# A change to a kernel

A Trainium2 kernel in raw Bass. Each change is traced through the code before it is run; then its result is given, and at the end why.

## The inputs

From the reference program:

~~~python
kernel_name = 'mk_gps_d1_gnn_r8_85d112'
~~~

The reference program's inputs, by name, type and shape:

~~~text
x: float32 [1250, 1024]
src: int32 [40000]
dst: int32 [40000]
L0_gnn_rms_w: float32 [1024]
L0_gnn_W_down: float32 [1024, 256]
L0_gnn_Wl: float32 [256, 256]
L0_gnn_Wr: float32 [256, 256]
L0_gnn_att: float32 [4, 64]
L0_gnn_W_up: float32 [256, 1024]
L0_mix_Wq: float32 [1024, 1024]
L0_mix_bq: float32 [1024]
L0_mix_Wk: float32 [1024, 1024]
L0_mix_bk: float32 [1024]
L0_mix_Wv: float32 [1024, 1024]
L0_mix_bv: float32 [1024]
L0_mix_Wo: float32 [1024, 1024]
L0_mix_bo: float32 [1024]
L0_ffn_gate_w: float32 [512, 1024]
L0_ffn_up_w: float32 [512, 1024]
L0_ffn_down_w: float32 [1024, 512]
L0_ffn_s_in: float32 [1]
L0_ffn_s_in_down: float32 [1]
~~~

## The kernel

This version passes the check below. Parts that the changes do not touch are left out, as marked.

~~~python
from contextlib import ExitStack
import concourse.bass as bass
from concourse import mybir
ALU = mybir.AluOpType
ACT = mybir.ActivationFunctionType
AX = mybir.AxisListType
F32 = mybir.dt.float32
I32 = mybir.dt.int32
BF16 = mybir.dt.bfloat16
I16 = mybir.dt.int16
F32R = mybir.dt.float32r
ds = bass.ds
N, D = 1250, 1024
E = 40000
HID, HEADS = 256, 4
DH = HID // HEADS
FF = 512
P = 128
KC = D // P
C = 125
# ... lines 21 to 25 left out
GP = 4
NPAIR = -(-(NT + NC - 1) // GP) * GP
NG = NPAIR // GP
PB = 3
XW = HID + 2 * HEADS
HALF = HID // 2
UPPER = HALF + 2 * HEADS
LAST_UPPER = 5 * 512 + 2 * HALF
# ... lines 34 to 40 stand in the diff
NJ = (NG - 1) // PERJ
BIG = 1.0e30
PAD_DST = 4000.0
EXPM = 0x7F800000
SLOPE = 0.2
EARLY = [4, 3, 3, 3, 3, 2, 2] + [0] * (NC - 7)
# ... lines 47 to 52 stand in the diff
def x_added(c):
    return 16 * sum(X_ADDS[c % 2:c + 1:2])
def x_load(sp, a, k, c):
    sp.dma_start(k.x_bo[:, c % 2, :], a["x"][C * c:C * c + C, :]).then_inc(k.s_xin[c % 2], 16)
def x_add(nc, k, c, rows, cols=slice(0, D)):
    nc.gpsimd.dma_start(k.x_bo[:, c % 2, cols], rows, accum_op=ALU.add).then_inc(k.s_xadd[c % 2], 16)
def piece_kept(eng, k, p, pieces):
    c, half = pieces[p]
    if c < 2:
        eng.wait_ge(k.s_xadd[c], 16 * (2 + half))
    else:
        eng.wait_ge(k.s_part, 16 * (p - 3))
# ... lines 65 to 72 stand in the diff
    def mark(self, ins):
        self.n += 1
        ins.then_inc(self.sem, 1)
        return self.base + self.n
    def wait(self, value=None):
        self.eng.wait_ge(self.sem, self.base + self.n if value is None else value)
# ... lines 79 to 81 left out
def allocate(nc, ctx):
    k = Tensors()
    def sb(name, shape, dt=F32):
        return ctx.enter_context(nc.sbuf_tensor(name, shape, dt))
    def at(tensor, size):
        return nc.sbuf_base - size
    k.src_list = nc.dram_tensor("src_list", (ROWS, TE), I32, kind="Internal").ap()
    k.dst_list = nc.dram_tensor("dst_list", (ROWS, TE), I32, kind="Internal").ap()
    k.xl_rows = nc.dram_tensor("xl_rows", (N, XW), F32, kind="Internal").ap()
    k.local_rows = nc.dram_tensor("local_rows", (PB * P, TE), BF16, kind="Internal").ap()
    k.chunk_list = nc.dram_tensor("chunk_list", (PB, P), I32, kind="Internal").ap()
    k.edge_rows = nc.dram_tensor("edge_rows", (NG, P, GP * XW), F32, kind="Internal").ap()
    k.phi_rows = nc.dram_tensor("phi_rows", (PANELS, P, N), F32, kind="Internal").ap()
    k.part_rows = nc.dram_tensor("part_rows", (C * NP_CHUNKS, D), F32, kind="Internal").ap()
    k.s_scat = ctx.enter_context(nc.semaphore("s_scat"))
    k.s_rows = ctx.enter_context(nc.semaphore("s_rows"))
    k.s_loc = [ctx.enter_context(nc.semaphore(f"s_loc{i}")) for i in range(2)]
    k.s_raw = [ctx.enter_context(nc.semaphore(f"s_raw{i}")) for i in range(2)]
    k.s_gath = [ctx.enter_context(nc.semaphore(f"s_gath{i}")) for i in range(SLOTS)]
    k.s_next = ctx.enter_context(nc.semaphore("s_next"))
    k.s_own_in = ctx.enter_context(nc.semaphore("s_own_in"))
    k.s_xadd = [ctx.enter_context(nc.semaphore(f"s_xadd{i}")) for i in range(2)]
    k.s_part = ctx.enter_context(nc.semaphore("s_part"))
    k.s_fin = ctx.enter_context(nc.semaphore("s_fin"))
    k.s_phi = [ctx.enter_context(nc.semaphore(f"s_phi{i}")) for i in range(2)]
    k.s_xin = [ctx.enter_context(nc.semaphore(f"s_xin{i}")) for i in range(2)]
    x_at = at(sb("x_all", [P, 2 * KC * N]), 4 * 2 * KC * N)
    k.x_hi = nc.alloc_sbuf_tensor_at("x_hi", [P, KC, N], F32R, offset=x_at)
    k.x_lo = nc.alloc_sbuf_tensor_at("x_lo", [P, KC, N], F32R, offset=x_at + 4 * KC * N)
    k.mix_w = nc.alloc_sbuf_tensor_at("mix_w", [P, KC, D], F32, offset=x_at)
    late_at = x_at + 4 * KC * D
    k.gnn_t = nc.alloc_sbuf_tensor_at("gnn_t", [P, 2, N], F32, offset=late_at)
    late_at += -(-8 * N // 32) * 32
    k.gate_q = nc.alloc_sbuf_tensor_at("gate_q", [P, 2, KC, KC, FF // KC], BF16, offset=late_at)
    late_at += 4 * KC * FF
    k.down_q = nc.alloc_sbuf_tensor_at("down_q", [P, KC, FF // P, P], BF16, offset=late_at)
    late_at += 2 * KC * FF
    k.own_rows = nc.alloc_sbuf_tensor_at("own_rows", [C, NC, HID], F32, offset=late_at)
    assert late_at + 4 * NC * HID <= x_at + 8 * KC * N
# ... lines 121 to 126 left out
    k.run_max = nc.alloc_sbuf_tensor_at("run_max", [P, PB * P, HEADS], F32, offset=k.parts_at + 4 * max_at)
    sum_words = max_at + PB * P * HEADS
    k.sum_at = nc.alloc_sbuf_tensor_at("sum_at", [1, NPAIR, 2], I32, offset=k.parts_at + 4 * sum_words)
    k.sum_row = nc.alloc_sbuf_tensor_at("sum_row", [1, 2, NPAIR], F32, offset=k.parts_at + 4 * (sum_words + 2 * NPAIR))
    assert sum_words + 4 * NPAIR <= NC * 2 * HID + 512
    k.w_peak = nc.alloc_sbuf_tensor_at("w_peak", [P, 512], F32, offset=at(parts, 4 * width) + 4 * NC * 2 * HID)
    seam_at = k.parts_at + 4 * (NC * 2 * HID + 512)
    k.next_keys = nc.alloc_sbuf_tensor_at("next_keys", [P, PB, 2], F32, offset=seam_at)
    k.edge_keys = nc.alloc_sbuf_tensor_at("edge_keys", [P, PB, 2], F32, offset=seam_at + 32)
    k.seam = nc.alloc_sbuf_tensor_at("seam", [P, 4, PB], F32, offset=seam_at + 64)
    k.seam_pen = nc.alloc_sbuf_tensor_at("seam_pen", [P, 3, PB], F32, offset=seam_at + 128)
    k.xr_parts = parts[0:C, 0:NC * 2 * HID].bitcast(F32R).rearrange("p (c s w) -> p c s w", c=NC, s=2)
    k.self_score = sb("self_score", [C, NC, HEADS])
    k.dst_local = sb("dst_local", [P, NPAIR], BF16)
# ... lines 141 to 148 left out
    k.w_amax = sb("w_amax", [P, 3, NJ * WB])
    k.w_scale = sb("w_scale", [P, 4, 3])
    k.bias_qkv = sb("bias_qkv", [P, 3, KC])
    k.part_iota = sb("part_iota", [P, 1])
    k.w_tile = k.score[:, :, :].rearrange("p (a i) h -> p a (i h)", a=3)
# ... lines 154 to 163 stand in the diff
    k.fs = ctx.enter_context(nc.sbuf_tensor("fs", [P, 8], F32))
    k.phi_c = ctx.enter_context(nc.sbuf_tensor("phi_c", [P, 2, KC, C], F32))
    k.x_bo = ctx.enter_context(nc.sbuf_tensor("x_bo", [C, 2, D], F32))
PANEL_ITEMS = [(j, role) for j in range(PANELS) for role in range(3)]
PANEL_NAMES = "L0_mix_Wk", "L0_mix_Wv", "L0_mix_Wq"
def local_load(sp, k, b):
    groups = min(LB, NG - LB * b)
    flat = k.local_rows.rearrange("(a r) t -> a (r t)", a=1)
    for part in ROWS_SPLIT:
        sp.dma_start(k.local_bc[part, b % 2, 0:groups, :].rearrange("p g t -> p (g t)"),
                     flat[:, LB * b * GP * TE:(LB * b + groups) * GP * TE].to_broadcast([part.stop - part.start, groups * GP * TE])
# ... lines 175 to 179 left out
def prepare(nc, a, k):
    ident, ident_b, xr_parts = k.ident, k.ident_b, k.xr_parts
    self_score, src_idx, dst_local, key_t, chunk_row, att_b = k.self_score, k.src_idx, k.dst_local, k.key_t, k.chunk_row, k.att_b
    kv, bias_qkv, part_iota, src_list, dst_list, xl_rows = k.kv, k.bias_qkv, k.part_iota, k.src_list, k.dst_list, k.xl_rows
    local_rows, chunk_list, x_hi, x_lo = k.local_rows, k.chunk_list, k.x_hi, k.x_lo
    with ExitStack() as ctx:
        def S(name, shape, dt=F32):
            return ctx.enter_context(nc.sbuf_tensor(name, shape, dt))
        def ps(name, shape, dt=F32, ctx=ctx):
            return ctx.enter_context(nc.psum_tensor(name, shape, dt))
        def sem(name, ctx=ctx):
            return ctx.enter_context(nc.semaphore(name))
        XB, BATCHES = 7, [(0, 2), (2, 5), (5, NC)]
        rows_at = -(-nc.sbuf_base // 32) * 32
        x_rows = S("x_rows", [C, XB, D])
        k.w_raw = nc.alloc_sbuf_tensor_at("w_raw", [P, 2, KC, P], F32, offset=rows_at)
        k.local_bc = nc.alloc_sbuf_tensor_at("local_bc", [C, 2, LB, GP * TE], BF16, offset=rows_at + 8 * KC * P)
        xl_keep = S("xl_keep", [C, NC, XW])
        wd_at = -(-nc.sbuf_base // 32) * 32
        wd = S("wd", [P, KC, HID])
        wd_lo = nc.alloc_sbuf_tensor_at("wd_lo", [P, KC, HID], F32R, offset=wd_at)
# ... lines 201 to 235 left out
        o.before = S("before", [C, C])
# ... lines 237 to 322 left out
        with nc.Block() as block:
            @block.sync
            def _(sp):
                dst1 = a["dst"].rearrange("(a e) -> a e", a=1)
                def load_x(c):
                    for part in ROWS_SPLIT:
                        sp.dma_start(x_rows[part, c % XB, :], a["x"][C * c:C * c + C, :][part, :]).then_inc(s_x[c], 16)
                load_x(0)
                for part in ROWS_SPLIT:
                    sp.dma_start(o.dst_i[part, :], a["dst"].rearrange("(p t) -> p t", p=C)[part, :]).then_inc(s_dsti, 16)
                for part in (slice(0, 112), slice(112, C - 1)):
                    sp.dma_start(o.next_i[part, :], a["dst"][1:E - EC + 1].rearrange("(p t) -> p t", t=EC)[part, :]).then_inc(s_dsti, 16)
# ... lines 335 to 348 left out
                for i, lst in enumerate((src_list, dst_list)):
                    flat = lst.rearrange("(a r) t -> a (r t)", a=1)
                    sp.dma_start(flat[:, E:ROWS * TE].rearrange("a (n w) -> a n w", w=PAD),
                                 pad_i[:, i:i + 1, :].to_broadcast([1, (ROWS * TE - E) // PAD, PAD])).then_inc(s_list, 16)
# ... lines 353 to 366 left out
                for c in range(NC):
                    sp.wait_ge(s_xlr, c + 1)
                    for part in ROWS_SPLIT:
                        sp.dma_start(xl_rows[C * c:C * c + C, :][part, :], xl_keep[part, c, :]).then_inc(s_store[c % 2], 16)
# ... lines 371 to 375 left out
            def _(pool):
                nc.gpsimd.memset(pad_i[:, 0, :], 0).then_inc(s_pad, 1)
                nc.gpsimd.memset(pad_i[:, 1, :], int(PAD_DST)).then_inc(s_pad, 1)
                nc.gpsimd.memset(xl_keep[:, :, HID + HEADS:XW], 0.0).then_inc(s_pad, 1)
# ... lines 380 to 508 left out
            def _(act):
                for i, name in enumerate(("L0_gnn_rms_w", "L0_mix_bq", "L0_mix_bk", "L0_mix_bv")):
                    act.dma_start(columns[KC * i:KC * (i + 1), :], a[name].rearrange("(k p) -> k p", p=P)).then_inc(s_col_in, 16)
                act.dma_start(att06[:, :], a["L0_gnn_att"].rearrange("(a h) d -> a (h d)", a=1).to_broadcast([P, HID])).then_inc(s_att_in, 16)
# ... lines 513 to 522 left out
                def normalise(c):
                    act.activation(x_rows[:, c % XB, :], x_rows[:, c % XB, :], ACT.Identity, bias=shift[:, c:c + 1],
                                   scale=rstd[:, c:c + 1]).then_inc(s_norm, 1)
                def high_down():
                    act.wait_ge(s_wd, KC)
                    act.activation(wd_hi[:, :, :], wd[:, :, :], ACT.Copy).then_inc(s_wdh, 1)
                def copy_xd(c):
# ... lines 530 to 535 left out
                    act.activation(xd[:, c % 2, :], ps_down[c % 2][0:C, 0:HID], ACT.Copy, scale=rn[:, c:c + 1]).then_inc(s_xd, 1)
# ... lines 537 to 545 left out
                def copy_lr(c):
# ... lines 547 to 551 left out
                    act.activation(xr[:, c % 2, :], ps_lr[0:C, HID:], ACT.Copy).then_inc(s_xlr, 1)
                    act.wait_ge(s_xlr, c + 1)
                    act.activation(xr_parts[:, c, 0, :], xr[:, c % 2, :], ACT.Copy).then_inc(s_hi, 1)
# ... lines 555 to 580 left out
            def _(v):
# ... lines 582 to 627 left out
                with v.If(v.value_load(o.unsorted[0:1, 0:1]) > 0):
# ... lines 629 to 648 left out
                    with v.Fori(0, EC) as t:
# ... lines 650 to 653 left out
                        oq.do(v.scalar_tensor_tensor(out=o.base, in0=o.node_row, scalar=o.dst_f[:, ds(t, 1)], in1=o.base,
                                                    op0=ALU.is_equal, op1=ALU.add))
                    v.tensor_copy(o.pos_i[:, :], o.pos_f).then_inc(s_pos, 1)
                def low_part(c):
                    v.wait_ge(s_xt, c + 1)
                    for h in range(2):
                        part = slice(4 * h, 4 * h + 4), slice(C * c, C * c + C)
                        t = v.tensor_tensor(x_lo[:, part[0], part[1]], ps_t[:, c % 2, h, 0:4 * C].rearrange("p (k n) -> p k n", k=4),
                                            x_hi[:, part[0], part[1]].bitcast(F32), ALU.subtract)
                    t.then_inc(s_lo, 1)
                def tables(c):
# ... lines 665 to 669 left out
                    q.do(v.tensor_reduce(zred[:, :], zsum[:, :].rearrange("p (a b) -> p a b", b=DH), AX.X, ALU.add))
# ... lines 671 to 725 left out
                for kk in range(2):
                    q.do(v.tensor_tensor(att_l[:, :], wlr[:, kk, 0:HID], att06[:, :], ALU.mult))
                    q.do(v.tensor_reduce(wla[:, kk, :], att_l[:, :].rearrange("p (a b) -> p a b", b=DH), AX.X, ALU.add))
# ... lines 729 to 735 left out
                for c in range(5, NC + 4):
# ... lines 737 to 741 left out
                    if c == NC + 2:
                        v.wait_ge(s_lt, 1)
                        q.mark(v.tensor_copy(src_idx[:, :], ps_t[:, 0, 0, 0:PB * P]))
                        q.do(v.tensor_copy(dst_local[:, :], ps_t[:, 1, 0, 0:NPAIR]))
# ... lines 746 to 749 left out
def score(nc, a, k):
# ... lines 751 to 755 left out
    ROLE_K, ROLE_V, ROLE_Q = 0, 1, 2
    ITEMS = PANEL_ITEMS
# ... lines 758 to 764 stand in the diff
    FIRST = [group_of(KC * t) for t in range(NTILE)]
    LOW_AT = [0, 0] + [FIRST[3 * (i - 1)] + 1 for i in range(2, NI)]
    tiles_of = lambda role: [t for t in range(NTILE) if ITEMS[t // 3][1] == role]
    K_TILES, V_TILES, Q_TILES = (tiles_of(r) for r in (ROLE_K, ROLE_V, ROLE_Q))
    E_TILES = sorted(K_TILES + Q_TILES)
# ... lines 770 to 781 left out
    with ExitStack() as ctx:
        def sb(name, shape, dt=F32):
            return ctx.enter_context(nc.sbuf_tensor("score_" + name, shape, dt))
        def ps(name, shape):
            return ctx.enter_context(nc.psum_tensor("score_" + name, shape, F32))
        def sem(name):
# ... lines 788 to 794 stand in the diff
        mask_t = sb("mask_t", [C, 2, GP * TE], F32R)
        w_hi = sb("w_hi", [P, 2, KC, P], F32R)
        w_lo = sb("w_lo", [P, 2, KC, P], F32R)
# ... lines 798 to 808 left out
        s_kept = [sem(f"s_kept{i}") for i in range(GS)]
# ... lines 810 to 828 left out
        with nc.Block() as block:
            @block.sync
            def _(sp):
# ... lines 832 to 835 left out
                def keep(g):
                    sp.wait_ge(s_gath[g % GS], 64 * (g // GS + 1))
                    sp.dma_start(k.edge_rows[g, :, :], gath[:, g % GS, :, :].rearrange("p q d -> p (q d)")).then_inc(s_kept[g % GS], 16)
# ... lines 839 to 854 left out
                load_tile(0)
                load_next_keys()
                for g in range(max(LAST_G, DONE[-1]) + 7):
# ... lines 858 to 864 stand in the diff
                            load_weights(i)
                    for n in range(1, 3 * NJ):
                        if g == 3 * n + 6:
# ... lines 868 to 870 left out
                            keep_phi(t)
                for i in range(2):
                    sp.wait_ge(s_raw[i], 16 * (NI // 2))
# ... lines 874 to 880 stand in the diff
                    if g >= GS:
                        pool.wait_ge(s_z, g - GS + 1)
                        pool.wait_ge(s_free, g - GS + 1)
                        pool.wait_ge(s_kept[g % GS], 16 * (g // GS))
                    for q in range(GP):
                        nc.gpsimd.indirect_dma_start(
                            out=gath[:, g % GS, q, :], out_offset=None, in_=xl_rows,
                            in_offset=bass.IndirectOffsetOnAxis(ap=src_idx[:, g * GP + q:g * GP + q + 1], axis=0)
                        ).then_inc(s_gath[g % GS], 16)
            @block.tensor
            def _(pe):
                chunk_regs = [pe.alloc_register(f"score_chunk{i}") for i in range(2 * GP)]
                def chunks_of(g):
                    regs = chunk_regs[0:min(2 * GP, NPAIR - g * GP)]
                    pe.load(regs, chunk_row[0:1, g * GP:g * GP + len(regs)])
                    return [pe.snap(r, min_val=0, max_val=NC - 1) for r in regs]
                def target_rows(g, cs):
# ... lines 898 to 901 left out
                    for q in range(GP):
                        for part in range(2):
                            m = pe.matmul(ps_x[:, u, q // 2, (q % 2) * HID:(q % 2 + 1) * HID],
                                          mask_t[:, u, q * TE:(q + 1) * TE],
                                          xr_flat[:, ds(cs[q] * (2 * HID) + part * HID, HID)],
                                          start=(part == 0), stop=(part == 1))
                    m.then_inc(s_xr, 1)
                def panel_units(first, last):
                    for m in range(first, last):
# ... lines 911 to 917 left out
                        acc, cols = ps_m[:, t % 3, 0:width], slice(lo, lo + width)
# ... lines 919 to 941 left out
                for g in range(LAST_G + 1):
                    if g < NG:
# ... lines 944 to 953 left out
                    if g + 1 < NG:
                        following = cs[GP:] if g % 2 == 0 else chunks_of(g + 1)
# ... lines 956 to 959 left out
            def _(act):
                def mask(g):
# ... lines 962 to 966 left out
                    act.activation(mask_t[:, g % 2, :], mask_t[:, g % 2, :].bitcast(F32), ACT.Relu, bias=1.0, scale=-1.0
# ... lines 968 to 971 left out
                def high(i):
# ... lines 973 to 975 left out
                    act.activation(w_hi[:, i % 2, :, :], w_raw[:, i % 2, :, :], ACT.Copy).then_inc(s_whi, 1)
# ... lines 977 to 1000 left out
                def rows_copy(n, what, j, i):
                    act.wait_ge(s_t, n + 1)
                    if what == "kv":
                        act.activation(kv[0:64, j, 0:64], ps_t[0:64, 0:64], ACT.Copy)
                        act.activation(kv[64:P, j, 64:P], ps_t[64:P, 64:P], ACT.Copy).then_inc(s_tfree, 1)
# ... lines 1006 to 1008 left out
                    act.activation(dst[:, lo:lo + count, :], ps_t[0:C, 0:count * P].rearrange("p (c f) -> p c f", c=count),
                                   ACT.Copy).then_inc(s_tfree, 1)
# ... lines 1011 to 1028 left out
            def _(v):
                own = Steps(v, s_v)
                def add(g):
# ... lines 1032 to 1035 left out
                    v.wait_ge(s_gath[g % GS], 64 * (g // GS + 1))
                    v.tensor_tensor(zb[:, u, :].rearrange("p (q d) -> p q d", q=GP), gath[:, g % GS, :, 0:HID],
                                    ps_x[:, u, :, :].rearrange("p h (q d) -> p (h q) d", q=2), ALU.add).then_inc(s_z, 1)
                    v.tensor_copy(k.score[:, g * GP:(g + 1) * GP, :], gath[:, g % GS, :, HID:HID + HEADS]).then_inc(s_free, 1)
                def reduce(g):
# ... lines 1041 to 1044 left out
                    part = k.score[:, g * GP:(g + 1) * GP, :]
                    v.wait_ge(s_free, g + 1)
                    v.tensor_tensor(part, part, e16[:, :].rearrange("p (q h) -> p q h", q=GP), ALU.add).then_inc(s_sc, 1)
# ... lines 1048 to 1059 left out
                def seams():
# ... lines 1061 to 1065 left out
                    own.do(v.tensor_tensor(same_next, last, k.next_keys[:, :, 1], ALU.is_equal))
# ... lines 1067 to 1075 left out
                for g in range(max(LAST_G, NG) + 3):
                    if g + 1 < NG:
# ... lines 1078 to 1081 left out
                    if g < NG:
# ... lines 1083 to 1086 left out
                    for n in range(3 * NJ):
                        if g == 3 * n + 4:
                            peak(n)
                            if n == 3 * NJ - 1:
                                v.wait_ge(s_wm, 3 * NJ)
                                own.do(v.tensor_reduce(k.w_scale[:, 1, :], k.w_amax[:, :, :], AX.X, ALU.max))
                v.wait_ge(s_sc, NG)
def maxima(nc, a, k):
    key = k.key_t
    with ExitStack() as ctx:
        def sb(name, shape, dt=F32):
            return ctx.enter_context(nc.sbuf_tensor("max_" + name, shape, dt))
        def ps(name, shape):
            return ctx.enter_context(nc.psum_tensor("max_" + name, shape, F32))
        def sem(name):
            return ctx.enter_context(nc.semaphore("max_" + name))
# ... lines 1103 to 1114 left out
        in_parts = lambda name, n, at: nc.alloc_sbuf_tensor_at("max_" + name, [HEADS, n, R], F32, offset=k.parts_at + 4 * R * at)
# ... lines 1116 to 1163 left out
        with nc.Block() as block:
            @block.sync
            def _(sp):
                for j in range(PANELS):
# ... lines 1168 to 1175 stand in the diff
                nc.gpsimd.iota(k.node_iota[:, :], pattern=[[1, C]], base=0, channel_multiplier=0,
                               allow_small_or_imprecise_dtypes=True).then_inc(s_const, 1)
                nc.gpsimd.memset(k.zeros[:, :], 0.0).then_inc(s_const, 1)
                nc.gpsimd.memset(on[:, 0, 0:1], -BIG).then_inc(s_on0, 1)
                nc.gpsimd.memset(on[:, 1, R - 1:R], -BIG).then_inc(s_on0, 1)
                q.mark(nc.gpsimd.tensor_scalar(real[:, :, :], key[:, :, :], 0.5, None, ALU.is_gt))
# ... lines 1182 to 1247 left out
            def _(act):
                def out_mix(first, last):
                    for i in range(first, last):
                        act.wait_ge(s_mix, i + 1)
                        act.activation(k.mix_w[:, i // 2, i % 2 * 512:(i % 2 + 1) * 512], ps_w[:, i % 2, :], ACT.Copy).then_inc(s_out, 1)
                act.wait_ge(s_same, 1)
                for b in range(PB):
                    act.activation(pen_b[:, b, :, 0:TE - 1], same[:, b, :].unsqueeze(1).to_broadcast([P, HEADS, TE - 1]),
                                   ACT.Copy, bias=-BIG, scale=BIG).then_inc(s_pen, 1)
                act.wait_ge(s_wback, 1)
                act.activation(k.w_scale[:, 0, :], ps_w[:, 1, 0:3], ACT.Copy).then_inc(s_wdone, 1)
                act.wait_ge(s_seam_t, 1)
                act.activation(pen_row[:, :, :].rearrange("p a r -> p (a r)"), ps_r[0:HEADS, :, :].rearrange("p a b -> p (a b)")[:, 0:3 * R],
                               ACT.Copy).then_inc(s_rows, 1)
                act.wait_ge(s_last_t, 1)
                act.activation(last[:, :], ps_r[:, 2, 0:R], ACT.Copy).then_inc(s_last_c, 1)
                out_mix(0, FILL[1])
                act.wait_ge(s_on_t, 1)
                act.activation(back[:, :, :, :], ps_l, ACT.Copy).then_inc(s_back, 1)
# ... lines 1267 to 1274 left out
                act.activation(k.prob[:, :, :], diff, ACT.Exp).then_inc(s_prob, 1)
# ... lines 1276 to 1278 left out
            def _(v):
# ... lines 1280 to 1300 left out
                for i, end in ((0, 0), (1, TE - 1)):
                    q.mark(v.tensor_tensor(edge_pen[:, i, :, :], key[:, :, :], key[:, :, end:end + 1].to_broadcast([P, PB, TE]),
                                           ALU.is_equal))
# ... lines 1304 to 1332 left out
                for b in range(PB):
                    v.wait_ge(s_m_t, b + 1)
                    m = ps_a[:, b, :].rearrange("p (h i) -> p i h", h=HEADS)
                    pairs = slice(b * P, (b + 1) * P)
                    q.mark(v.tensor_tensor(diff[:, pairs, :], k.score[:, pairs, :], m, ALU.subtract))
# ... lines 1338 to 1340 left out
                for b in range(PB):
                    m = ps_a[:, b, :].rearrange("p (h i) -> p i h", h=HEADS)
                    pairs = slice(b * P, (b + 1) * P)
                    q.mark(v.tensor_tensor(k.run_max[:, pairs, :], m,
                                           last[:, pairs].unsqueeze(2).to_broadcast([P, P, HEADS]), ALU.mult))
# ... lines 1346 to 1350 left out
def twos_over_blocks(row, nb):
    return row.rearrange("p (n t) -> p n t", t=2).unsqueeze(2).to_broadcast([row.shape[0], nb, 8, 2])
class PairQuantiser:
    def __init__(self, v, steps, amax, small, work, coarse):
        self.v, self.q, self.amax, self.small, self.work, self.coarse = v, steps, amax, small, work, coarse
        self.nb = 1024 // 16
        self.blocks = lambda ap: ap.rearrange("p (n s) -> p n s", s=16)
    def wide(self, i, j):
        return self.small[:, i, j * self.nb:(j + 1) * self.nb].unsqueeze(2).to_broadcast([P, self.nb, 16])
    def scales(self, kind, sixth):
        v, q = self.v, self.q
        t, inv = self.amax[:, kind, :], self.small[:, 1, :]
        twos = self.scale_twos().rearrange("p (n t) -> p n t", t=2)
        p2 = self.coarse[:, 0:NJ * WB]
# ... lines 1365 to 1367 left out
        q.do(v.tensor_tensor(twos, inv.unsqueeze(2).to_broadcast([P, NJ * WB, 2]), p2.unsqueeze(2).to_broadcast([P, NJ * WB, 2]), ALU.subtract))
        q.do(v.tensor_scalar(t, twos[:, :, 0], 2.0 ** -20, -1.0, ALU.max, ALU.mult))
        q.do(v.reciprocal(inv, t))
    def scale_twos(self):
        return self.small[:, 0, :].bitcast(BF16)
# ... lines 1373 to 1381 left out
    def product(self, out, j):
        scale = self.scale_twos()[:, 2 * j * self.nb:2 * (j + 1) * self.nb]
        return self.v.tensor_tensor(by_twos(out), by_twos(self.coarse), twos_over_blocks(scale, self.nb), ALU.mult)
def aggregate(nc, a, k):
    w_rows = weight_rows(a)
    ident = k.ident
    NW = 3 * NJ
    GS, OS = AGG_SLOTS, 4
    DQ = 2
# ... lines 1391 to 1394 left out
    STEP_AT = [2 + (NG - 9) * p // len(PIECES) + kk // 2 for p, kk in STEPS]
    ENDS_AT = [max(at for at, (q, kk) in zip(STEP_AT, STEPS) if q == p) for p in range(len(PIECES))]
    with ExitStack() as ctx:
        def sb(name, shape, dt=F32):
            return ctx.enter_context(nc.sbuf_tensor("agg_" + name, shape, dt))
        def sem(name):
            return ctx.enter_context(nc.semaphore("agg_" + name))
# ... lines 1402 to 1412 stand in the diff
        o_flat = ps_o.rearrange("p a b -> p (a b)")
# ... lines 1414 to 1420 stand in the diff
        s_extra = sem("s_extra")
        s_agg = sem("s_agg")
        s_phi_o = sem("s_phi_o")
# ... lines 1424 to 1433 left out
        with nc.Block() as block:
            @block.sync
            def _(sp):
                def load_edges(g):
                    sp.wait_ge(s_agg, g - GS + 1)
                    edge_load(sp, k, g)
# ... lines 1440 to 1451 left out
                for g in range(GS, NG):
                    load_edges(g)
                    if g == GS:
                        load_pair(1)
                    if g == GS + 4:
                        load_phi(1)
                    if g == GS + 8:
                        for c in range(2, 7):
                            sp.dma_start(phi_o[:, c - 2, :, :], k.phi_rows[0:3, :, C * c:C * c + C].rearrange("k p n -> p k n")).then_inc(s_phi_o, 16)
                    if g >= GS + 22 and (g - GS - 22) % 6 == 0 and (g - GS - 22) // 6 < 5:
                        part = slice((g - GS - 22) // 3, (g - GS - 22) // 3 + 2)
                        sp.dma_start(k.own_rows[:, part, :], k.xl_rows[C * part.start:C * part.stop, 0:HID].rearrange("(c p) f -> p c f", p=C)
# ... lines 1464 to 1467 left out
                sp.dma_start(k.w_up[:, :, :], a["L0_gnn_W_up"].rearrange("(k p) o -> p k o", p=P)).then_inc(k.s_fin, 16)
                for i, name in enumerate(("L0_ffn_s_in", "L0_ffn_s_in_down")):
                    sp.dma_start(k.fs[:, i:i + 1], a[name].rearrange("(a f) -> a f", a=1).to_broadcast([P, 1])).then_inc(k.s_fin, 16)
# ... lines 1471 to 1478 stand in the diff
                    c, half = PIECES[p]
                    cols = slice(half * 512, (half + 1) * 512)
                    pool.wait_ge(s_piece, p + 1)
                    if c < 2:
                        pool.wait_ge(k.s_xadd[c], 16 * (1 + half))
                        x_add(nc, k, c, piece[:, :], cols)
                    else:
                        nc.gpsimd.dma_start(k.part_rows[C * c:C * c + C, cols], piece[:, :]).then_inc(k.s_part, 16)
                for g in range(NG):
# ... lines 1488 to 1496 left out
            def _(pe):
                for b in range(6):
                    pe.matmul(ps_o[0:C, b, :], zeros[:, 0:C], zeros[:, :], start=True, stop=False, skip_group_check=True)
                sum_regs = [[pe.alloc_register(f"agg_sum{i}_{n}") for n in range(2 * GP)] for i in range(2)]
# ... lines 1501 to 1507 stand in the diff
                    pe.wait_ge(s_weigh, g + 1)
                    pe.wait_ge(s_extra, 2 * g + 2)
                    for q in range(GP):
                        lhs = hot[:, g % OS, q, :]
                        if q == DQ:
                            pe.wait_ge(s_scaled, g + 1)
                        pe.matmul(o_flat[0:C, ds(at[2 * q], HALF)], lhs, gath[:, g % GS, q, 0:HALF],
                                  start=False, stop=False, skip_group_check=True)
                        m = pe.matmul(o_flat[0:C, ds(at[2 * q + 1], UPPER)], lhs, gath[:, g % GS, q, HALF:XW],
# ... lines 1517 to 1539 left out
                for g in range(NG):
# ... lines 1541 to 1546 left out
                    following = places_of(g + 1) if g + 1 < NG else None
                    aggregate_group(g, at)
                    at = following
                pe.wait_ge(s_out, NW)
                pe.wait_ge(s_piece, len(PIECES))
# ... lines 1552 to 1562 stand in the diff
                    if p:
                        piece_kept(act, k, p - 1, PIECES)
                    act.activation(piece[:, :], ps_y, ACT.Copy).then_inc(s_piece, 1)
                def out_tile(n):
                    kind, j = n // 8, n % 8
                    act.wait_ge(s_dense, n + 1)
                    if kind == 2:
                        act.activation(k.down_q[:, j, :, :], ps_w, ACT.Copy).then_inc(s_out, 1)
                    else:
                        src = ps_w.rearrange("p q (i b) -> p q i b", b=2)
                        dst = k.gate_q[:, kind, j, :, :].rearrange("p (b q) i -> p b q i", b=2)
                        act.activation(dst[:, 0, :, :], src[:, :, :, 0], ACT.Copy)
                        act.activation(dst[:, 1, :, :], src[:, :, :, 1], ACT.Copy).then_inc(s_out, 1)
                def size_pair(m):
                    act.wait_ge(s_clip, m + 1)
                    act.activation(coarse[:, :], work[:, :], ACT.Abs, scale=COARSE).then_inc(s_size, 1)
                for g in range(NG + 1):
                    if g < NG:
# ... lines 1581 to 1590 left out
            def _(v):
                own = Steps(v, s_v)
                own.do(v.reciprocal(k.w_scale[:, 3, :], k.w_scale[:, 0, :]))
                own.do(v.tensor_scalar(k.w_scale[:, 1, :], k.w_scale[:, 3, :], 2688.0, None, ALU.mult))
                own.do(v.tensor_scalar(k.w_scale[:, 2, :], k.w_scale[:, 1, :], 1.0 + 2.0 ** -22, None, ALU.mult))
                own.mark(v.reciprocal(k.w_scale[:, 3, :], k.w_scale[:, 1, :]))
# ... lines 1597 to 1611 stand in the diff
                    one_hot(g)
                    m, kind, j = (g - 1) // 6, (g - 1) // 24, (g - 1) // 6 % 4
                    if g == 0:
# ... lines 1615 to 1634 left out
                v.wait_ge(s_agg, NG)
class RowQuantiser:
    def __init__(self, v, steps, amax, small, work, coarse):
        self.v, self.q, self.amax, self.small, self.work, self.coarse = v, steps, amax, small, work, coarse
    def scales(self, x, width):
# ... lines 1640 to 1642 left out
        t, inv = (self.small[0:C, i, 0:nb] for i in (0, 3))
        twos = self.scale_twos(nb).rearrange("p (n t) -> p n t", t=2)
        p2 = self.small[0:C, 1, :].bitcast(BF16)[:, 0:nb]
# ... lines 1646 to 1649 left out
        q.do(v.tensor_tensor(twos, inv.unsqueeze(2).to_broadcast([C, nb, 2]), p2.unsqueeze(2).to_broadcast([C, nb, 2]), ALU.subtract))
        q.do(v.tensor_scalar(t, twos[:, :, 0], 2.0 ** -20, -1.0, ALU.max, ALU.mult))
        q.do(v.reciprocal(inv, t))
    def scale_twos(self, nb):
        return self.small[0:C, 2, :].bitcast(BF16)[:, 0:2 * nb]
    def clipped(self, x, width):
# ... lines 1656 to 1659 left out
        q.do(v.tensor_tensor(blocks(a), blocks(x), self.small[0:C, 3, 0:nb].unsqueeze(2).to_broadcast([C, nb, 16]), ALU.mult))
# ... lines 1661 to 1672 left out
def finish(nc, a, k, out):
    gnn_t, mix_w, ident_b, w_up, fs, phi_c, x_bo = k.gnn_t, k.mix_w, k.ident_b, k.w_up, k.fs, k.phi_c, k.x_bo
    with ExitStack() as ctx:
        def sb(name, shape, dt=F32):
            return ctx.enter_context(nc.sbuf_tensor("fin_" + name, shape, dt))
        def sem(name):
            return ctx.enter_context(nc.semaphore("fin_" + name))
# ... lines 1680 to 1682 left out
        coarse = k.parts[:, 3 * D:3 * D + D // 2].bitcast(BF16)
        x1 = sb("x1", [C, 3, D])
        amax = sb("amax", [C, D // 16])
# ... lines 1686 to 1693 stand in the diff
        xq_t = k.misc[:, D // 2:D // 2 + KC * C // 2].bitcast(BF16).rearrange("p (k n) -> p k n", k=KC)
        hq = sb("hq", [C, FF], BF16)
        hq_t = sb("hq_t", [P, FF // P, C], BF16)
# ... lines 1697 to 1703 left out
        in_prob = k.prob[0:C, :, :].rearrange("p i h -> p (i h)")
# ... lines 1705 to 1714 left out
        ps_th = ps_all[:, 5, 0:256].bitcast(BF16).rearrange("p (k n) -> p k n", k=FF // P)
# ... lines 1716 to 1753 left out
        quant_x = RowQuantiser(nc.vector, None, amax, small, work, coarse)
        quant_h = RowQuantiser(nc.vector, None, hid_amax, hid_small, hid_work[:, 0, :], hid_coarse)
        HEAD = 4
        with nc.Block() as block:
# ... lines 1758 to 1778 left out
            def _(pool):
                pool.wait_ge(k.s_own_in, 16 * 5)
                pool.wait_ge(s_own, 1)
                for c in range(HEAD, NC):
                    pool.wait_ge(s_gnn, c - 1)
                    nc.gpsimd.tensor_tensor(own_part[:, c % 2, :].rearrange("p (h d) -> p h d", h=HEADS),
                                            k.own_rows[:, c, :].rearrange("p (h d) -> p h d", h=HEADS),
                                            node[:, 3, c, :].unsqueeze(2).to_broadcast([C, HEADS, DH]), ALU.mult
# ... lines 1787 to 1915 left out
            def _(act):
                def copy_x(b):
# ... lines 1918 to 1920 left out
                    act.activation(xq_t[:, :, :], ps_tx[:, :, 0:C], ACT.Copy).then_inc(s_xqt, 1)
                def copy_h(b):
# ... lines 1923 to 1925 left out
                    act.activation(hq_t[:, :, :], ps_th[:, 0:FF // P, 0:C], ACT.Copy).then_inc(s_hqt, 1)
                def deviation(c):
# ... lines 1928 to 1930 left out
                    act.activation(std, spread, ACT.Sqrt, bias=eps[:, 0:1], scale=1.0 / D).then_inc(s_root, 1)
                def load_root():
                    act.activation(eps[:, 1:2], eps[:, 0:1], ACT.Sqrt)
                def size_x(c):
                    act.wait_ge(s_clip_x, c + 1)
                    act.activation(coarse[0:C, 0:D], work[0:C, 0:D], ACT.Abs, scale=COARSE).then_inc(s_size_x, 1)
                def size_h(b):
                    act.wait_ge(s_clip_h, b + 1)
                    act.activation(hid_coarse[:, 0:FF], hid_work[:, 0, :], ACT.Abs, scale=COARSE).then_inc(s_size_h, 1)
                def gate(b):
# ... lines 1941 to 1943 left out
                    act.activation(e[:, :], ps_g[0:C, 0, :], ACT.Silu, scale=fs[0:C, 5:6]).then_inc(s_e, 1)
                def result(b):
# ... lines 1946 to 1948 left out
                    act.activation(y[:, b % 2, :], ps_dn[0:C, :, :].rearrange("p a b -> p (a b)"), ACT.Copy,
                                   scale=fs[0:C, 7:8]).then_inc(s_t, 1)
                def normalise(c):
                    act.wait_ge(s_scale, c + 1)
                    act.activation(h, x1[:, c % 3, :], ACT.Identity, bias=shift, scale=rstd).then_inc(s_h, 1)
                def copy_gnn(c):
                    act.wait_ge(s_gt, c + 1)
                    act.activation(k.gnn_t[:, :, c * C:(c + 1) * C], ps_gt.rearrange("p (h n) -> p h n", h=2),
                                   ACT.Copy).then_inc(s_gtc, 1)
                act.activation(tail[:, :], ps_all[0:C, 5, 0:2 * HALF + UPPER], ACT.Copy).then_inc(s_tail, 1)
# ... lines 1959 to 2003 left out
            def _(v):
# ... lines 2005 to 2026 left out
                def node_rows(c):
# ... lines 2028 to 2031 left out
                    scale = node[:, 0, c, :].rearrange("p (a h) -> p a h", a=2).unsqueeze(3).to_broadcast([C, 2, HEADS // 2, DH])
# ... lines 2033 to 2170 left out
~~~

## The check

Each version is built for the chip and then run in the instruction-level simulator with its race detector on. The run must end, and the outputs must be finite and agree with the reference within bounds. A version can fail by a data race, a semaphore race, a deadlock, NaN or inf, wrong values, a read of memory that it has not written, or a refusal by the build. The simulator fills memory that was never written with NaN and refuses most reads of bytes that still belong to an earlier tile. The race detector takes semaphore waits and drains, with what follows from them, as order. Queue order serves between TensorE's matmuls and transposes, except in the row-tile case below; on another engine it does not order a compute instruction's write after an earlier compute instruction's read, whatever the distance. It also counts as data races, when nothing orders them, two engines on one PSUM bank and 32-partition quadrant, reads included; two matmuls from different row tiles of one tiling mode into one bank and quadrant; and two Pool instructions in which different Q7 cores both read or both write the same 16 partitions, the cores being counted from each operand's start partition. A wait on an engine's compute instruction covers its earlier compute instructions. Most reads of SBUF or PSUM bytes last written under another tensor's name are refused, padding included.

## Change 1, to the kernel above

~~~diff
--- before.py
+++ after.py
@@ -34,7 +34,8 @@
 PANELS = D // P
 TILES = [(0, 418), (418, 416), (834, 416)]
 SLOTS = 5
-AGG_SLOTS = 6
+GATH_SLOTS = 5
+AGG_SLOTS = GATH_SLOTS + 1
 LB = 2
 ROWS_SPLIT = slice(0, 112), slice(112, C)
 PERJ = 10
@@ -47,6 +48,8 @@
 NP_CHUNKS = len([n for n in EARLY if n])
 X_ADDS = [1 + (2 if c < 2 else 1 if EARLY[c] else 0) for c in range(NC)]
 WB = 512 // 16
+STAYS = NG - GATH_SLOTS
+ORDER = sorted(range(STAYS, NG), key=lambda g: g % GATH_SLOTS) + list(range(STAYS))
 assert NC * C == N and NJ * PERJ + 1 == NG and NPAIR <= PB * P
 class Tensors:
     pass
@@ -65,8 +68,12 @@
 def bias_rows(a):
     return a["L0_mix_bo"].rearrange("(a f) -> a f", a=1).to_broadcast([C, D])
 def edge_load(sp, k, g):
-    sp.dma_start(k.agg_gath[:, g % AGG_SLOTS, :, :].rearrange("p q d -> p (q d)"), k.edge_rows[g, :, :]
+    sp.dma_start(k.agg_gath[:, g % AGG_SLOTS, :, :].rearrange("p q d -> p (q d)"), k.edge_rows[ORDER[g], :, :]
                  ).then_inc(k.s_load[g % AGG_SLOTS], 16)
+def edges_there(eng, k, g):
+    loads = g // AGG_SLOTS + (g % AGG_SLOTS >= GATH_SLOTS)
+    if loads:
+        eng.wait_ge(k.s_load[g % AGG_SLOTS], 16 * loads)
 class Steps:
     def __init__(self, eng, sem):
         self.eng, self.sem, self.base, self.n = eng, sem, 0, 0
@@ -154,10 +161,13 @@
     return k
 def allocate_late(nc, ctx, k):
     k.s_load = [ctx.enter_context(nc.semaphore(f"s_load{i}")) for i in range(AGG_SLOTS)]
-    k.agg_gath = ctx.enter_context(nc.sbuf_tensor("agg_gath", [P, AGG_SLOTS, GP, XW], F32))
+    late_at = nc.sbuf_base
     k.prob = ctx.enter_context(nc.sbuf_tensor("prob", [P, PB * P, HEADS], F32))
     k.node_iota = ctx.enter_context(nc.sbuf_tensor("node_iota", [P, C], F32))
     k.zeros = ctx.enter_context(nc.sbuf_tensor("zeros", [1, 512], BF16))
+    k.late_pad = ctx.enter_context(nc.sbuf_tensor("late_pad", [P, (k.gath_at - nc.sbuf_base) // 4], F32))
+    assert late_at < k.gath_at == nc.sbuf_base
+    ctx.enter_context(nc.sbuf_tensor("gath_room", [P, AGG_SLOTS, GP, XW], F32))
 def allocate_last(nc, ctx, k):
     k.ps_all = ctx.enter_context(nc.psum_tensor("ps_all", [P, 8, 512], F32))
     k.w_up = ctx.enter_context(nc.sbuf_tensor("w_up", [P, 2, D], F32))
@@ -758,7 +768,7 @@
     NI, NTILE = len(ITEMS), 3 * len(ITEMS)
     GU = NG - 2
     UNITS = [KC * NTILE * g // GU for g in range(GU)] + [KC * NTILE] * 3
-    GS = 5
+    GS = GATH_SLOTS
     def group_of(unit):
         return max(g for g in range(GU) if UNITS[g] <= unit)
     DONE = [group_of(KC * t + KC - 1) for t in range(NTILE)]
@@ -788,7 +798,10 @@
             return ctx.enter_context(nc.semaphore("score_" + name))
         early = sb("early", [P, 8 * KC * P // 4 + 2 * LB * GP * TE // 2])
         w_raw, local_bc = k.w_raw, k.local_bc
-        gath = sb("gath", [P, GS, GP, XW])
+        k.gath_at = nc.sbuf_base
+        sb("gath_room", [P, GS, GP, XW])
+        k.agg_gath = nc.alloc_sbuf_tensor_at("agg_gath", [P, AGG_SLOTS, GP, XW], F32, offset=k.gath_at)
+        gath = k.agg_gath
         zb = sb("zb", [P, 2, GP * HID])
         neg_iota = k.part_iota[0:C, :]
         e16 = sb("e16", [P, GP * HEADS])
@@ -858,7 +871,7 @@
                     for b in range(2, -(-NG // LB)):
                         if g == (2 if b == 2 else LB * b - 1):
                             local(b)
-                    if g < NG:
+                    if g < STAYS:
                         keep(g)
                     for i in range(2, NI):
                         if g == (2 if i == 2 else LOW_AT[i - 2] + GS):
@@ -874,7 +887,7 @@
                 for i in range(3):
                     sp.wait_ge(s_qkept[i], 16 * PANELS)
                 for i in range(GS):
-                    sp.wait_ge(s_kept[i], 16 * len(range(i, NG, GS)))
+                    sp.wait_ge(s_kept[i], 16 * len(range(i, STAYS, GS)))
             @block.gpsimd
             def _(pool):
                 for g in range(NG):
@@ -1168,8 +1181,7 @@
                     if j >= WO:
                         sp.wait_ge(s_mix, 2 * (j - WO) + 2)
                     sp.dma_start(wo[:, j % WO, :], wo_dram[j, :, :]).then_inc(s_wo[j % WO], 16)
-                for g in range(AGG_SLOTS):
-                    edge_load(sp, k, g)
+                edge_load(sp, k, GATH_SLOTS)
             @block.gpsimd
             def _(pool):
                 q = Steps(pool, s_p)
@@ -1402,11 +1414,11 @@
         gath = k.agg_gath
         hot = sb("hot", [P, OS, GP, C])
         phi_o = sb("phi_o", [P, 5, 3, C])
-        piece = sb("piece", [C, 512])
+        piece = k.late_pad[0:C, 0:512]
         work = sb("work", [P, 1024])
         coarse = sb("coarse", [P, 1024], BF16)
         xq = sb("xq", [P, 2, 1024], BF16)
-        small = sb("small", [P, 2, NJ * WB])
+        small = k.late_pad[:, 512:512 + 2 * NJ * WB].rearrange("p (a b) -> p a b", a=2)
         zeros, node_iota = k.zeros, k.node_iota
         w_pair = [k.score[:, :, :].rearrange("p i h -> p (i h)")[:, 0:1024], k.misc[:, :]]
         ps_o, ps_m = k.ps_all[:, 0:6, :], k.ps_all[:, 6:8, :]
@@ -1414,7 +1426,6 @@
         ps_y = ps_m[0:C, 0, :]
         ps_w = ps_m[:, 1, 0:256].bitcast(BF16).rearrange("p (b f) -> p b f", f=P)
         phi_of = lambda c: k.phi_c[:, c, :, :] if c < 2 else phi_o[:, c - 2, :, :]
-        s_load = k.s_load
         s_weigh = sem("s_weigh")
         s_scaled = sem("s_scaled")
         s_hot = sem("s_hot")
@@ -1471,8 +1482,8 @@
             @block.gpsimd
             def _(pool):
                 def extras(g):
-                    pool.wait_ge(s_load[g % GS], 16 * (g // GS + 1))
-                    pairs = slice(g * GP, (g + 1) * GP)
+                    edges_there(pool, k, g)
+                    pairs = slice(ORDER[g] * GP, (ORDER[g] + 1) * GP)
                     nc.gpsimd.tensor_copy(gath[:, g % GS, :, HID:HID + HEADS], k.prob[:, pairs, :]).then_inc(s_extra, 1)
                     nc.gpsimd.tensor_copy(gath[:, g % GS, :, HID + HEADS:XW], k.run_max[:, pairs, :]).then_inc(s_extra, 1)
                 def add_piece(p):
@@ -1501,7 +1512,7 @@
                 sum_flat = k.sum_at[:, :, :].rearrange("a i h -> a (i h)")
                 def places_of(g):
                     regs = sum_regs[g % 2]
-                    pe.load(regs, sum_flat[0:1, g * 2 * GP:(g + 1) * 2 * GP])
+                    pe.load(regs, sum_flat[0:1, ORDER[g] * 2 * GP:(ORDER[g] + 1) * 2 * GP])
                     return [pe.snap(r, min_val=0, max_val=LAST_UPPER) for r in regs]
                 def aggregate_group(g, at):
                     pe.wait_ge(s_hot, g + 1)
@@ -1552,11 +1563,11 @@
             @block.scalar
             def _(act):
                 def scale_rows(g):
-                    act.wait_ge(s_load[g % GS], 16 * (g // GS + 1))
+                    edges_there(act, k, g)
                     for q in range(DQ, GP):
                         for h in range(HEADS):
                             part = gath[:, g % GS, q, h * DH:(h + 1) * DH]
-                            t = act.activation(part, part, ACT.Copy, scale=k.prob[:, g * GP + q, h:h + 1])
+                            t = act.activation(part, part, ACT.Copy, scale=k.prob[:, ORDER[g] * GP + q, h:h + 1])
                     t.then_inc(s_scaled, 1)
                 def out_piece(p):
                     act.wait_ge(s_step, sum(EARLY[c] for c, _ in PIECES[:p + 1]))
@@ -1597,15 +1608,15 @@
                 own.do(v.tensor_scalar(k.w_scale[:, 1, :], k.w_scale[:, 1, :], 1.0 / 6.0, None, ALU.mult))
                 quant = PairQuantiser(v, own, k.w_amax, small, work[:, :], coarse[:, :])
                 def weigh(g):
-                    v.wait_ge(s_load[g % GS], 16 * (g // GS + 1))
+                    edges_there(v, k, g)
                     rows = gath[:, g % GS, 0:DQ, 0:HID].rearrange("p q (h d) -> p q h d", h=HEADS)
-                    v.tensor_tensor(rows, rows, k.prob[:, g * GP:g * GP + DQ, :].unsqueeze(3).to_broadcast([P, DQ, HEADS, DH]),
+                    v.tensor_tensor(rows, rows, k.prob[:, ORDER[g] * GP:ORDER[g] * GP + DQ, :].unsqueeze(3).to_broadcast([P, DQ, HEADS, DH]),
                                     ALU.mult).then_inc(s_weigh, 1)
                 def one_hot(g):
                     if g >= OS:
                         v.wait_ge(s_agg, g - OS + 1)
                     v.tensor_tensor(hot[:, g % OS, :, :], node_iota[:, :].unsqueeze(1).to_broadcast([P, GP, C]),
-                                    k.dst_local[:, g * GP:(g + 1) * GP].unsqueeze(2).to_broadcast([P, GP, C]), ALU.is_equal
+                                    k.dst_local[:, ORDER[g] * GP:(ORDER[g] + 1) * GP].unsqueeze(2).to_broadcast([P, GP, C]), ALU.is_equal
                                     ).then_inc(s_hot, 1)
                 for g in range(NG):
                     weigh(g)
@@ -1686,8 +1697,8 @@
         small = sb("small", [C, 4, D // 16])
         hid_amax = sb("hid_amax", [C, FF // 16])
         hid_small = sb("hid_small", [C, 4, FF // 16])
-        e = sb("e", [C, FF])
-        hid = sb("hid", [C, FF])
+        e = k.late_pad[0:C, 0:FF]
+        hid = k.late_pad[0:C, FF:2 * FF]
         hid_work = k.prob[0:C, :, :].rearrange("p i h -> p (i h)")[:, 0:2 * FF].rearrange("p (i f) -> p i f", i=2)
         hid_coarse = hid_work[:, 1, :].bitcast(BF16)
         xq = k.misc[0:C, 0:D // 2].bitcast(BF16)
~~~

### Trace

1. Hunks, in the order of the diff.
 - Constants: `GATH_SLOTS = 5`, `AGG_SLOTS` stays 6. `STAYS`, `ORDER` are new.
 - `edge_load` reads `edge_rows[ORDER[g]]`; `edges_there` computes the wait on `s_load`.
 - `allocate_late`: `agg_gath` is no longer allocated there; `late_pad` and `gath_room` are.
 - `score`: `gath` becomes `agg_gath`, placed at `gath_at` with six slots over a five-slot room.
 - `keep(g)` only for `g < STAYS`; the closing `s_kept` counts shrink.
 - `maxima`: one load, for g = 5, replaces six.
 - `aggregate`: `piece` and `small` lie in `late_pad`; `s_load` alias removed; `extras`, `places_of`, `scale_rows`, `weigh`, `one_hot` index by `ORDER[g]`.
 - `finish`: `e` and `hid` lie in `late_pad`.

2. Numbers. E = 40000 with 128-edge tiles gives 313 tiles (TE taken as 128, since `mask_t[:, u, q * TE:(q + 1) * TE]` is a stationary operand with P output rows). With NC = 10, NPAIR = 4·ceil(322/4) = 324 and NG = 81. NJ = 8 and 8·10+1 = 81, as the assert asks. STAYS = 76. Residues mod 5 of 76..80 are 1, 2, 3, 4, 0, so ORDER = [80, 76, 77, 78, 79, 0, 1, ..., 75], a permutation of 81 groups.

3. Do the resident groups sit where the aggregation looks? Score puts g in slot g % 5: 80 in 0, 76 in 1, 77 in 2, 78 in 3, 79 in 4. Aggregation trip 0 uses slot 0 and ORDER[0] = 80; trip 1 uses slot 1 and 76; trip 4 uses slot 4 and 79. They agree. Trip 5 uses slot 5 and ORDER[5] = 0, fetched by `edge_load(sp, k, GATH_SLOTS)`.

4. `edges_there` counts. g = 0..4: zero loads, no wait. g = 5: 0+1, so `s_load[5]` ≥ 16. g = 6: 1+0, `s_load[0]` ≥ 16. g = 11: 1+1, `s_load[5]` ≥ 32. g = 80: slot 2, 13, so 208; loads to slot 2 are g = 8, 14, ..., 80, thirteen of them. For slot 5 the loads are g = 5, 11, ..., 77, thirteen; at 77 the formula gives 12+1. The counts are met exactly.

5. Could a later load fill an earlier wait? `sp.wait_ge(s_agg, g - GS + 1)` for g = 11 demands 6, so group 5 was consumed by TensorE, which first waited on `s_hot`, `s_weigh`, `s_extra` and, at `q == DQ`, `s_scaled`. Every engine that waited for the first load has passed it. No ambiguous semaphore value, and the overwrite of a slot follows all its users.

6. Score's slot reuse. For g = 76 Pool waits `s_kept[1]` ≥ 16·15; keeps of slot 1 are 1, 6, ..., 71, fifteen. For g = 80, `s_kept[0]` ≥ 256; keeps 0, 5, ..., 75 are sixteen. The closing waits use `range(i, STAYS, GS)`, 16 for slot 0 and 15 for the rest. No wait outruns its increments, so there is no hang.

7. Removing `keep` for 76..80 also removes SP's wait on those gathers. Is their landing still observed? `v.wait_ge(s_gath[g % GS], 64 * (g // GS + 1))` in `add(g)` covers all four transfers of the group, and Vector's last line `v.wait_ge(s_sc, NG)` comes after all reads. The aggregation is in a later block. Rows 76..80 of `edge_rows` stay unwritten, but ORDER[5:] reaches only 0..75.

8. Slot width. One slot is 4·264·4 = 4224 bytes; `score_gath_room` holds five, so slot 5 of `agg_gath` lies over the start of `zb`. In score the index is `g % GS` with GS = 5, so slot 5 is untouched there and `zb` is read under its own name. Later slot 5 is written by the maxima load before any read, under `agg_gath`. Slots 0..4 were written by the indirect transfers with all XW columns, under the same name and the same handle `k.agg_gath`. No naming violation.

9. Do slots 0..4 survive the maxima phase? `allocate_late` pads up to `gath_at` and reserves `gath_room` with AGG_SLOTS slots, so stack allocations made afterwards begin above it. In bytes: `early` is (2048+1024) words = 12288; `prob` 6144, `node_iota` 500 rounded to 512, `zeros` 1024, together 7680. `late_pad` gets 4608 bytes = 1152 words. The assert checks the address. Nothing printed in maxima writes into the room besides slot 5.

10. `late_pad` uses. `piece` takes words 0..511, `small` 512..1023 (2·8·32 = 512), both within 1152. They are disjoint, so the Scalar write of `piece` and Vector's work on `small` do not meet. `e` takes 0..511 and `hid` 512..1023 in finish. `small[:, 0, :].bitcast(BF16)` acts on a contiguous last dimension, 256 fp32, legal. All uses keep the name `late_pad`, and `piece` and `e` are written whole on C rows before being read; the writers of `small` and `hid` are partly in lines left out, with order unchanged.

11. Is the last `piece` transfer out before finish writes `e`? The last piece belongs to chunk 6 and goes by `part_rows` with `k.s_part`. The wait that closes it is not printed (Pool's lines 1488 to 1496 or finish's). In the older layout `piece` started 15500-odd bytes above the shared base (`hot` 8000, `phi_o` 7500), while finish had `x1` 12288, `amax` 256, `small` 1024, the hidden ones 640, then `e` from about 14208 and `hid` from 16256, if the left-out lines allocate nothing. The older `e` and `hid` already covered those bytes, so the hazard seems not new; it stays a residual doubt.

12. Order of accumulation. Six banks are opened with `start=True` and zeros; every group then adds with `start=False` at addresses from `sum_flat[0:1, ORDER[g] * 2 * GP:...]`. The Trainium skill says a matmul without the first flag adds where the bit is set, so any order gives the same sum up to rounding. `prob`, `run_max`, `dst_local` and `sum_at` all use ORDER[g]; DQ splits q, not g. Register parity stays `g % 2`. Nothing printed reads `ps_o` before the end.

13. Space. Aggregate grows by the 4608-byte pad less 4096 for `piece` and `small`, 512 net; finish likewise, by `e` and `hid`. Maxima grows by 4608 and its total cannot be formed from the printed lines. Score is unchanged.

14. Weighing. Slots, counts, indices and names agree on first, middle and last trips. The riskiest new access is the aggregation reading slots 0..4 with no load wait; `v.wait_ge(s_gath[g % GS], 64 * (g // GS + 1))` in score closes it, together with the pad and room in `allocate_late`. Remaining doubts are the unseen wait for the last piece and maxima's space. The forecast is a pass.

Verdict before the run: it passes the check (chance of passing: 82 in 100).

### Result

The version passed the check. It also gave the right result on a Trainium2 chip.

## Why change 1 passed

A near version read memory that it had not written, or went out of bounds:

~~~text
RuntimeError: Attempt to read data for sbuf tensor agg_gath (id: 105) accessed memory that's potentially conflicting with
  - score_gath (line 794, 
~~~

From that version to this one:

~~~diff
--- before.py
+++ after.py
@@ -168,5 +168,5 @@
     k.late_pad = ctx.enter_context(nc.sbuf_tensor("late_pad", [P, (k.gath_at - nc.sbuf_base) // 4], F32))
     assert late_at < k.gath_at == nc.sbuf_base
-    k.agg_gath = ctx.enter_context(nc.sbuf_tensor("agg_gath", [P, AGG_SLOTS, GP, XW], F32))
+    ctx.enter_context(nc.sbuf_tensor("gath_room", [P, AGG_SLOTS, GP, XW], F32))
 def allocate_last(nc, ctx, k):
     k.ps_all = ctx.enter_context(nc.psum_tensor("ps_all", [P, 8, 512], F32))
@@ -800,5 +800,7 @@
         w_raw, local_bc = k.w_raw, k.local_bc
         k.gath_at = nc.sbuf_base
-        gath = sb("gath", [P, GS, GP, XW])
+        sb("gath_room", [P, GS, GP, XW])
+        k.agg_gath = nc.alloc_sbuf_tensor_at("agg_gath", [P, AGG_SLOTS, GP, XW], F32, offset=k.gath_at)
+        gath = k.agg_gath
         zb = sb("zb", [P, 2, GP * HID])
         neg_iota = k.part_iota[0:C, :]
~~~

Trips 0 to 4 of the aggregation read rows that no transfer of their own brings in. `edges_there` gives 0 loads for them, and `maxima` now loads only `edge_load(sp, k, GATH_SLOTS)`. The rows are those gathered in `score`, so three things must match: address, slot and tensor name.

The address is `offset=k.gath_at` of the one tensor `k.agg_gath`; `assert late_at < k.gath_at == nc.sbuf_base` and the six-slot `gath_room` keep later stack allocations off it. The slot is held by `ORDER`: with NG = 81 it begins 80, 76, 77, 78, 79, which `score` left in slots 0, 1, 2, 3, 4. The name is held by `k.agg_gath = nc.alloc_sbuf_tensor_at("agg_gath", ...)` followed by `gath = k.agg_gath`, so the indirect transfers write under the name that is read later.

The near version made `agg_gath` a second tensor in `allocate_late` and gathered into `sb("gath", ...)`. Its message names a read of `agg_gath` against `score_gath`; likely it is one of the first five trips' reads. The deciding rule comes from the check: most reads of bytes last written under another tensor's name are refused. The message applies it.

Slot 5 lies over the start of `zb`, but `score` indexes with `g % GS`, GS = 5, and the `maxima` load writes that slot as `agg_gath` before it is read.

The trace in hindsight. Step 8 decided it: one handle, `k.agg_gath`, for the gathers and the later reads, with slot 5 rewritten before use. Steps 3 and 4 supplied the slot match and the load counts, which recount correctly.

Step 2 took TE as 128, and NT stands in a left-out line. Step 9's 4608 bytes assume that `early` and `late_at` start at the same base, which is not printed. Step 10 leaned on left-out writers of `small` and `hid`. Step 11 left open the wait behind the last `piece` transfer, and step 13 could not total the space of `maxima`. The pass settles for this version in the simulator what hung on these points, though not the figures themselves: the build had room, and no race on `late_pad` was reported. The chip's right result was reported separately.

To carry over. When a later phase takes over data left in SBUF by an earlier one instead of reloading it, check that both use the same tensor name as well as the same address and slot order, and that every slot without a load was written under that name.
